# A change to a kernel

A Trainium2 kernel in Tile for eight cores. Each change is traced through the code before it is run; then its result is given, and at the end why.

## The inputs

From the reference program:

~~~python
kernel_name = 'mk_hybrid_d1_jaxref_r8_c8e238'
~~~

The reference program's inputs, by name, type and shape, before any split over the cores:

~~~text
L0_attn_a_x: bfloat16 [4, 512, 256]
L0_attn_a_W_Q: bfloat16 [16, 256, 128]
L0_attn_a_W_K: bfloat16 [16, 256, 128]
L0_attn_a_W_V: bfloat16 [16, 256, 128]
L0_attn_a_W_O: bfloat16 [16, 128, 256]
L0_attn_a_b_Q: bfloat16 [16, 128]
L0_attn_a_b_K: bfloat16 [16, 128]
L0_attn_a_b_V: bfloat16 [16, 128]
L0_attn_a_b_O: bfloat16 [256]
L0_attn_b_Wqa: bfloat16 [256, 64]
L0_attn_b_Wqb: bfloat16 [64, 3072]
L0_attn_b_Wkva: bfloat16 [256, 128]
L0_attn_b_Wkvb: bfloat16 [64, 4096]
L0_attn_b_Wout: bfloat16 [2048, 256]
L0_ffn_conv_w: bfloat16 [256, 2]
L0_ffn_Wq: bfloat16 [256, 128]
L0_ffn_Wk: bfloat16 [256, 128]
L0_ffn_Wv: bfloat16 [256, 256]
L0_ffn_Wg: bfloat16 [256, 256]
L0_ffn_router_w: bfloat16 [16, 16, 2]
L0_ffn_Wout: bfloat16 [256, 256]
~~~

## The kernel

This version passes the check below. Parts that the changes do not touch are left out, as marked.

~~~python
import contextlib
import numpy as np
import ml_dtypes
import concourse.bass as bass
from concourse.libnrt import CoreAddress, get_dma_mask_from_physical, logical_to_physical_core_id
from concourse import mybir
F32 = mybir.dt.float32
BF = mybir.dt.bfloat16
I32 = mybir.dt.int32
AF = mybir.ActivationFunctionType
ALU = mybir.AluOpType
AX = mybir.AxisListType
GROUP = [list(range(8))]
EPS = 1e-5
LO, HI = 1e-25, 1e20
GUARD = mybir.ALL_ENGINES
def eight_engines(mask):
    out, n = 0, 0
    for b in reversed(range(16)):
        if mask >> b & 1 and n < 8:
            out, n = out | 1 << b, n + 1
    assert n == 8
    return out
def input_shard_spec():
    b = ("core_a", "core_b")
    h = ("hbm", None)
    return {
        "L0_attn_a_x": (b, None, None),
        "L0_attn_a_W_Q": ("hbm", None, None),
        "L0_attn_a_W_K": ("hbm", None, None),
        "L0_attn_a_W_V": ("hbm", None, None),
        "L0_attn_a_W_O": ("hbm", None, None),
        "L0_attn_a_b_Q": h,
        "L0_attn_a_b_K": h,
        "L0_attn_a_b_V": h,
    }
def _tables():
    pos = np.arange(512, dtype=np.float64)
    th = 10000.0 ** (-2.0 * np.arange(32) / 64.0)
    ang = pos[:, None] * th[None, :]
    cos = np.repeat(np.cos(ang), 2, axis=1)
    sin = np.repeat(np.sin(ang), 2, axis=1)
    rope = np.zeros((8, 128, 2, 64), np.float32)
    for c in range(8):
        p = 8 * np.arange(64) + c
        rope[c, :64, 0] = cos[p].T
        rope[c, 64:, 0] = cos[p].T
        rope[c, :64, 1] = sin[p].T
        rope[c, 64:, 1] = sin[p].T
    mask = np.zeros((8, 128, 16), np.float32)
    for c in range(8):
        for k in range(128):
            for i in range(16):
                mask[c, k, i] = 1.0 if 8 * (k % 16) + k // 16 <= 8 * i + c else 0.0
    inv = 10000.0 ** (-np.arange(0, 8, 2) / 8.0)
    rel = np.zeros((128, 8), np.float32)
    for ch in range(128):
        f = inv[ch % 4]
        for d in range(4):
            rel[ch, d] = np.cos(d * f)
            rel[ch, 4 + d] = np.sin(d * f)
    ident = np.eye(128, dtype=np.float32)
    hs = np.zeros((128, 2, 128), np.float32)
    for q in range(128):
        for v in range(256):
            if q // 8 == v // 16:
                hs[q, v // 128, v % 128] = 1.0
    st = np.zeros((128, 2, 4, 64), np.float32)
    eb = np.zeros((64, 4, 2, 128), np.float32)
    for v in range(256):
        for t in range(4):
            st[v % 128, v // 128, t, 16 * t + v // 16] = 1.0 / 16.0
            eb[16 * t + v // 16, t, v // 128, v % 128] = 1.0
    eq = np.zeros((64, 4, 128), np.float32)
    for p in range(64):
        for q in range(128):
            if p % 16 == q // 8:
                eq[p, p // 16, q] = 1.0
    lc = np.zeros((64, 65), np.float32)
    for p in range(64):
        for m in range(64):
            lc[p, m] = 1.0 if p % 16 == m % 16 and p // 16 <= m // 16 else 0.0
        lc[p, 64] = (p // 16 + 1) / 2.0
    st = np.concatenate([st, st], axis=3)
    zero = lambda m: np.concatenate([m, np.zeros_like(m)], axis=0)
    eb, eq = np.concatenate([eb, eb], axis=0), zero(eq)
    lc = np.concatenate([np.concatenate([lc[:, :64], lc[:, :64]], axis=1), lc[:, 64:]], axis=1)
    lc = zero(lc)
    lc[64:, 128] = lc[:64, 128]
    return rope, mask, rel, ident, hs, st, eb, lc, eq
def kernel(tc, ins, outs):
    nc = tc.nc
    A = lambda n: ins["L0_attn_a_" + n]
    B = lambda n: ins["L0_attn_b_" + n]
    Fi = lambda n: ins["L0_ffn_" + n]
# ... lines 96 to 115 left out
    ):
        def bank(shape, dt=F32):
            return pp.tile(shape, dt, name="bank", tag="bank")
# ... lines 119 to 121 left out
        mhalf = cp.tile([128, 2], F32, name="mhalf")
        nc.gpsimd.memset(mhalf[:], -0.5)
        warm = cp.tile([1, 1], F32, name="warm")
        nc.gpsimd.memset(warm[:], 0.0)
        x_p = ap.tile([128, 4, 256], BF, name="x_p")
# ... lines 127 to 129 left out
        idf = cp.tile([128, 128], F32, name="idf")
        idb = cp.tile([128, 128], BF, name="idb")
        wq = ap.tile([128, 8, 2, 128], BF, name="wq", tag="wq")
        wk = ap.tile([128, 8, 2, 128], BF, name="wk", tag="wk")
        wv = ap.tile([128, 8, 2, 128], BF, name="wv", tag="wv")
        wo = ap.tile([128, 8, 256], BF, name="wo")
        nc.gpsimd.dma_start(out=idb[:], in_=t_idb[:, :])
        def load_w(w, n, h0, eng=nc.sync):
            eng.dma_start(out=w[:, h0:h0 + 4], in_=A(n)[h0:h0 + 4].rearrange("h (p c) e -> p h c e", c=2))
        b8 = ap.tile([8, 3, 128], BF, name="b8")
        nc.scalar.activation(warm[:], warm[:], AF.Exp)
        sel = ap.tile([128, 1], F32, name="sel")
# ... lines 142 to 148 left out
        dmask = ap.tile([128, 128], F32, name="dmask")
# ... lines 150 to 154 left out
        bo_b = ap.tile([128, 256], BF, name="bo_b")
        nc.sync.dma_start(out=bo_b[:], in_=A("b_O")[None, :].broadcast_to((128, 256)))
        ones_f = cp.tile([128, 1], F32, name="ones_f")
        nc.gpsimd.memset(ones_f[:], 1.0)
        def guard(rc, n):
            ok = sp.tile([128, n], F32, name="g_ok", tag="g_ok")
            cnt = sp.tile([128, 1], F32, name="g_cnt", tag="g_cnt")
            nc.vector.tensor_scalar(ok[:], rc, LO, None, ALU.is_ge)
            nc.vector.scalar_tensor_tensor(ok[:], rc, HI, ok[:], ALU.is_le, ALU.mult)
            nc.vector.tensor_reduce(cnt[:], ok[:], AX.X, ALU.add)
            return cnt
        def guard_flag(cnt, n):
            flag = sp.tile([1, 1], I32, name="g_flag", tag="g_flag")
            ps = bank([1, 1])
            nc.tensor.matmul(ps[:], lhsT=ones_f[:], rhs=cnt[:], start=True, stop=True)
            nc.vector.tensor_scalar(flag[:], ps[:], 128.0 * n, None, ALU.is_lt)
            return flag
        def keep_warm(after, n):
            sh = after.shape
            ps = bank([128, 512])
            v = after if after.dtype == BF else after.bitcast(BF)[:, 1::2]
            w = v.shape[-1]
            rhs = v if w >= 512 else v.unsqueeze(1).broadcast_to((sh[0], 512 // w, w))
            if w > 512:
                rhs = v[:, 0:512]
            for _ in range(n):
                nc.tensor.matmul(ps[:], lhsT=idb[:sh[0]], rhs=rhs, start=True, stop=True)
        eps_t = cp.tile([128, 1], F32, name="eps_t")
        nc.gpsimd.memset(eps_t[:], EPS)
        def layernorm(x3, xn3, P, n, after):
            s6 = sp.tile([P, n, 6], F32, name="s6", tag="s6")
            mv = sp.tile([P, n, 2], F32, name="mv", tag="mv")
            rs = sp.tile([P, n], F32, name="rs", tag="rs")
            sd = sp.tile([P, n], F32, name="sd", tag="sd")
            for t in range(n):
                nc.vector.bn_stats(s6[:, t], x3[:, t])
            for t in range(n):
                nc.vector.bn_aggr(mv[:, t], s6[:, t])
            nc.scalar.activation(sd[:], mv[:, :, 1], AF.Sqrt, bias=eps_t[:P])
            nc.vector.reciprocal(rs[:], sd[:])
            nc.scalar.activation(warm[:], sd[0:1, 0:1], after, scale=0.0)
            for t in range(n):
                nc.vector.tensor_scalar(xn3[:, t], x3[:, t], mv[:, t, 0:1], rs[:, t:t + 1], ALU.subtract, ALU.mult)
        def load_sqrt(after):
            nc.scalar.activation(warm[:], after, AF.Sqrt, scale=0.0)
        s6 = ap.tile([128, 4, 6], F32, name="a_s6")
        mv = ap.tile([128, 4, 2], F32, name="a_mv")
        ve = ap.tile([128, 4], F32, name="a_ve")
        rs = ap.tile([128, 4], F32, name="a_rs")
        rsc = ap.tile([128, 4], F32, name="a_rsc")
        xT = ap.tile([128, 2, 512], BF, name="xT")
        nc.vector.memset(xT[:, 0], 0.0)
        wth = cp.tile([128, 2, 4, 128], BF, name="wth")
        wtl = cp.tile([128, 2, 4, 128], BF, name="wtl")
# ... lines 209 to 211 left out
        for _ in range(7):
            nc.tensor.matmul(ps0[:], lhsT=xT[:, 0, 0:128], rhs=xT[:, 0], start=True, stop=True)
        psx = bank([128, 2, 512], BF)
        for t in range(4):
# ... lines 216 to 219 left out
        for t in range(4):
            nc.vector.bn_stats(s6[:, t], x_p[:, t])
            nc.vector.bn_aggr(mv[:, t], s6[:, t])
            if t % 2:
                tt = slice(t - 1, t + 1)
                nc.vector.tensor_scalar(ve[:, tt], mv[:, tt, 1], EPS, None, ALU.add)
                nc.gpsimd.tensor_tensor(rs[:, tt], ve[:, tt], mhalf[:], ALU.pow)
        mt = ap.tile([128, 4, 4, 32], BF, name="mt")
# ... lines 228 to 236 left out
        mr = ap.tile([128, 512], BF, name="mr")
        nc.vector.tensor_copy(mr[:], psm[:])
        rsB = ap.tile([128, 512], F32, name="rsB")
        CS = {}
        def rstd_pe():
            CS["r"] = ps = bank([128, 512])
            for t in range(4):
                nc.tensor.matmul(ps[:, 128 * t:128 * t + 128], lhsT=rs[:, t:t + 1].broadcast_to((128, 128)), rhs=idf[:], start=True, stop=True)
        def rstd_dve():
            nc.vector.tensor_copy(rsB[:], CS.pop("r")[:])
        ones = ap.tile([128, 128], BF, name="ones")
        nc.gpsimd.memset(ones[:], 1.0)
        cs = ap.tile([128, 3, 8, 128], BF, name="cs")
        cs_hi = {}
        def colsum_pe(n, h0, h1):
            CS[n, h0] = ps = bank([128, 4, 128])
            first = n is None
            for i, w in enumerate((wq, wk) if first else ((wq, wk, wv)[n],)):
                for c in range(2):
                    nc.tensor.matmul(ps[:, i:i + h1 - h0], lhsT=ones[:], rhs=w[:, h0:h1, c], start=(c == 0), stop=(c == 1))
        def colsum_act(n, h0, h1):
            k = 2 if n is None else h1 - h0
            CS["hi", n, h0] = hi = wp.tile([128, 4, 128], BF, name="cs_hi")
            nc.scalar.copy(hi[:, 0:k], CS[n, h0][:, 0:k])
        def colsum_dve(n, h0, h1):
            k = 2 if n is None else h1 - h0
            dst = cs[:, 0:2, 0] if n is None else cs[:, n, h0:h1]
            nc.vector.scalar_tensor_tensor(dst, CS.pop(("hi", n, h0))[:, 0:k], sel[:, 0:1], CS.pop((n, h0))[:, 0:k], ALU.mult, ALU.add)
        def colsum(n, h0, h1):
            for f in (colsum_pe, colsum_act, colsum_dve):
                f(n, h0, h1)
        bT = cp.tile([128, 3, 8], F32, name="bT")
        bvT = ap.tile([128, 8], BF, name="bvT")
        def biases_pe():
            CS["b"] = psb = bank([128, 3, 8], BF)
            for n in range(3):
                nc.tensor.transpose(psb[:, n], b8[:, n], idb[:8, :8])
        def biases_dve():
            psb = CS.pop("b")
            nc.vector.tensor_copy(bT[:], psb[:])
            nc.vector.tensor_copy(bvT[:], psb[:, 2])
        vh = ap.tile([128, 4, 8, 129], BF, name="vh")
        vl = ap.tile([128, 4, 8, 129], BF, name="vl")
        nc.gpsimd.memset(vl[:, :, :, 128:129], 0.0)
        nc.gpsimd.memset(vh[:, :, :, 128:129], 1.0)
        QK = {}
        def qk_main(h):
            QK[h] = pss = [bank([128, 512]), bank([128, 512])]
            for n, w in enumerate((wq, wk)):
                for c in range(2):
                    nc.tensor.matmul(pss[n][:], lhsT=w[:, h, c], rhs=xT[:, c], start=(c == 0), stop=False)
        def qk_mean(h):
            for n in range(2):
                g = slice(32 * n, 32 * n + 3)
                nc.tensor.matmul(QK[h][n][:], lhsT=cs[g, n, h], rhs=mr[g], start=False, stop=True)
            QK["t", h] = [wp.tile([128, 512], F32, name="qf")] + [wp.tile([128, 512], BF, name=nm) for nm in ("qh", "ql", "kh", "kl")]
        def qk_out(h, which):
            pss, (qf, qh, ql, kh, kl) = QK[h], QK["t", h]
            if which == "qf":
                nc.vector.tensor_tensor(qf[:], pss[0][:], rsB[:], ALU.mult)
            elif which == "kh":
                nc.scalar.copy(kh[:], pss[1][:])
            elif which == "qh":
                nc.scalar.activation(qh[:], qf[:], AF.Identity, bias=bT[:, 0, h:h + 1])
            elif which == "kl":
                nc.vector.tensor_tensor(kl[:], pss[1][:], kh[:], ALU.subtract)
            else:
                nc.vector.scalar_tensor_tensor(ql[:], qf[:], bT[:, 0, h:h + 1], qh[:], ALU.add, ALU.subtract)
        def proj_qk(h):
            if h not in QK:
                qk_main(h)
            qk_mean(h)
            for which in ("qf", "kh", "qh", "kl", "ql"):
                qk_out(h, which)
            return QK["t", h][1:]
        def proj_v(g):
            pss = [bank([128, 4, 128]) for t in range(4)]
            hh = slice(4 * g, 4 * g + 4)
            for t in range(4):
                for c in range(2):
                    nc.tensor.matmul(pss[t][:], lhsT=xT[:, c, 128 * t:128 * t + 128], rhs=wv[:, hh, c], start=(c == 0), stop=False)
            for t in range(4):
                gr = slice(32 * t, 32 * t + 3)
                nc.tensor.matmul(pss[t][:], lhsT=mr[gr, 128 * t:128 * t + 128], rhs=cs[gr, 2, hh], start=False, stop=True)
            for t in range(4):
                nc.scalar.activation(vh[:, t, hh, 0:128], pss[t][:], AF.Identity, scale=rs[:, t:t + 1])
                nc.vector.scalar_tensor_tensor(vl[:, t, hh, 0:128], pss[t][:], rs[:, t:t + 1], vh[:, t, hh, 0:128], ALU.mult, ALU.subtract)
        zh = ap.tile([128, 8, 4, 128], BF, name="zh")
        zl = ap.tile([128, 8, 4, 128], BF, name="zl")
        at_a = (0, 4, 8, 7)
        blk = {(j, q): at_a[j] + q - j for j in range(4) for q in range(j, 4)}
        def scores(qh, ql, kh, kl):
            pf = wp.tile([128, 10, 128], F32, name="pf")
            ph = wp.tile([128, 10, 128], BF, name="ph")
            pl = wp.tile([128, 10, 128], BF, name="pl")
# ... lines 332 to 350 left out
        rcA = ap.tile([128, 8, 4], F32, name="rcA")
        def weighted(h, ph, pl):
            rc = rcA[:, h]
            zn = wp.tile([128, 4, 128], F32, name="zn")
            znh = wp.tile([128, 4, 128], BF, name="znh")
            znl = wp.tile([128, 4, 128], BF, name="znl")
            for half in range(2):
                pz = bank([128, 2, 129])
                for qq in range(2):
# ... lines 360 to 364 left out
                    for n, (p, v, b, j) in enumerate(seq):
                        nc.tensor.matmul(pz[:, qq], lhsT=p[:, b], rhs=v[:, j, h], start=(n == 0), stop=(n == len(seq) - 1))
                r2 = slice(2 * half, 2 * half + 2)
                nc.vector.reciprocal(rc[:, r2], pz[:, :, 128])
                nc.vector.tensor_tensor(zn[:, r2], pz[:, :, 0:128], rc[:, r2].unsqueeze(2).broadcast_to((128, 2, 128)), ALU.mult)
            nc.scalar.copy(znh[:], zn[:])
            nc.gpsimd.tensor_tensor(znl[:], zn[:], znh[:], ALU.subtract)
            return znh, znl
        def transp(h, znh, znl):
            if h < 7:
                pt = bank([128, 2, 4, 128], BF)
                pts = [pt[:, 0], pt[:, 1]]
            else:
                pts = [bank([128, 4, 128], BF)[:] for _ in range(2)]
            for p, z in zip(pts, (znh, znl)):
                for q in range(4):
                    nc.tensor.transpose(p[:, q], z[:, q], idb[:])
            if h < 7:
                nc.scalar.copy(zh[:, h], pts[0])
                nc.scalar.copy(zl[:, h], pts[1])
            else:
                for k in (slice(0, 2), slice(2, 4)):
                    nc.scalar.copy(zh[:, h, k], pts[0][:, k])
                nc.vector.tensor_copy(zl[:, h], pts[1])
        xr = ap.tile([128, 4, 256], F32, name="xr")
        bo2 = ap.tile([128, 256], F32, name="bo2")
        def bias_rows():
            ps = bank([128, 256])
            for h in range(8):
                nc.tensor.matmul(ps[:], lhsT=bvT[:, h:h + 1].broadcast_to((128, 128)), rhs=wo[:, h], start=(h == 0), stop=(h == 7))
            nc.vector.scalar_tensor_tensor(bo2[:], bo_b[:], 0.5, ps[:], ALU.mult, ALU.add)
            nc.vector.tensor_copy(bo_h[:], bo2[:])
            nc.gpsimd.tensor_tensor(bo_l[:], bo2[:], bo_h[:], ALU.subtract)
            for t in range(2):
                nc.vector.scalar_tensor_tensor(xr[:, t], x_p[:, t], 0.5, bo2[:], ALU.mult, ALU.add)
        bo_h = ap.tile([128, 256], BF, name="bo_h")
        bo_l = ap.tile([128, 256], BF, name="bo_l")
        half = ap.tile([128, 128], BF, name="half")
        nc.vector.tensor_scalar(half[:], idb[:], 0.5, None, ALU.mult)
        def rows_in(qs):
            for q in qs:
                for e, r in ((half, x_p[:, q]), (idb, bo_h[:]), (idb, bo_l[:])):
                    nc.tensor.matmul(po[q][:], lhsT=e[:], rhs=r, start=False, stop=False)
        po = [None] * 4
        def outproj(heads, qs=range(4)):
            for q in qs:
                if po[q] is None:
                    po[q] = bank([128, 256])
                for h in heads:
                    for zz in (zh, zl):
                        nc.tensor.matmul(po[q][:], lhsT=zz[:, h, q], rhs=wo[:, h], start=(h == 0 and zz is zh), stop=(h == 7 and zz is zl))
        cw = cp.tile([128, 2, 2], F32, name="cw")
        rd = cp.tile([128, 256], F32, name="rd")
        wr = cp.tile([128, 2, 16], F32, name="wr")
        wvc = cp.tile([128, 2, 256], F32, name="wvc")
        vm = cp.tile([128, 2, 16], F32, name="vm")
        wvh = cp.tile([128, 2, 256], BF, name="wvh")
        wvl = cp.tile([128, 2, 256], BF, name="wvl")
        lcb = cp.tile([128, 128], BF, name="lcb")
        def ffn_prep():
# ... lines 425 to 444 left out
            for c in range(2):
                wb = wr[:, c].unsqueeze(1).broadcast_to((128, 4, 16))
                for rep in range(2):
                    places = slice(4 * rep, 4 * rep + 28, 9)
                    hi = wth[:, c].rearrange("p t (s h) -> p (t s) h", h=16)[:, places]
                    lo = wtl[:, c].rearrange("p t (s h) -> p (t s) h", h=16)[:, places]
                    nc.vector.tensor_copy(hi, wb)
                    nc.vector.tensor_tensor(lo, wb, hi, ALU.subtract)
        def safe_a():
            V, M, T = nc.vector, nc.tensor.matmul, nc.tensor.transpose
            SA = 1.0 / float(np.sqrt(128.0))
            neg = wp.tile([128, 128], F32, name="neg", tag="znl")
# ... lines 457 to 461 left out
            with tc.For_i(0, 8) as h:
                one = bass.ds(h, 1)
                qk = []
                wh = wp.tile([128, 3, 128], BF, name="wh", tag="qh")
                for n, w in enumerate((wq, wk)):
# ... lines 467 to 469 left out
                    for c in range(2):
                        M(ps[:], lhsT=wh[:, c], rhs=xT[:, c], start=(c == 0), stop=False)
                    g = slice(32 * n, 32 * n + 3)
                    M(ps[:], lhsT=wh[g, 2], rhs=mr[g], start=False, stop=True)
                    f = wp.tile([128, 512], F32, name="sq%d" % n, tag="qf")
                    V.tensor_tensor(f[:], ps[:], rsB[:], ALU.mult)
# ... lines 476 to 479 left out
                vf = wp.tile([128, 4, 128], F32, name="vf", tag="ph")
                wf = wp.tile([128, 256], F32, name="wf", tag="znh")
                V.tensor_tensor(vf[:], vh[:, :, one, 0:128].rearrange("p t o e -> p t (o e)"), vl[:, :, one, 0:128].rearrange("p t o e -> p t (o e)"), ALU.add)
                V.tensor_copy(wf[:], wo[:, one].rearrange("p o f -> p (o f)"))
                zn = wp.tile([128, 4, 128], F32, name="szn", tag="zn")
                zT = wp.tile([128, 4, 128], F32, name="szT", tag="zn")
                for q in range(4):
                    n = 128 * (q + 1)
                    mx, l = (sp.tile([128, 1], F32, name=nm) for nm in ("mx", "sl"))
                    P = wp.tile([128, 512], F32, name="sP", tag="pf")
                    PT = wp.tile([128, 4, 128], F32, name="sPT", tag="pl")
                    ps = bank([128, 512])
                    M(ps[:, 0:n], lhsT=qf[:, n - 128:n], rhs=kf[:, 0:n], start=True, stop=True)
                    V.tensor_copy(P[:, 0:n], ps[:, 0:n])
                    V.tensor_tensor(P[:, n - 128:n], P[:, n - 128:n], neg[:], ALU.add)
# ... lines 495 to 497 left out
                    V.tensor_reduce(l[:], P[:, 0:n], AX.X, ALU.add)
                    V.reciprocal(l[:], l[:])
                    pt = bank([128, 4, 128])
                    for j in range(q + 1):
# ... lines 502 to 511 left out
                for q in range(4):
                    pw = bank([128, 256])
                    M(pw[:], lhsT=zT[:, q], rhs=wf[:], start=True, stop=True)
                    V.tensor_tensor(snd[:, q], snd[:, q], pw[:], ALU.add)
        EN = mybir.EngineType
        P, Z, qk = {}, {}, {}
# ... lines 518 to 542 left out
        fq = cp.tile([128, 2, 128], BF, name="fq")
        fk = cp.tile([128, 2, 128], BF, name="fk")
        fks = cp.tile([128, 2, 128], BF, name="fks")
        fv = cp.tile([128, 2, 256], BF, name="fv")
        fg = cp.tile([128, 2, 256], BF, name="fg")
        cwb = cp.tile([128, 2, 2], BF, name="cwb")
        rwb = cp.tile([128, 256, 2], BF, name="rwb")
# ... lines 550 to 553 left out
        fo = cp.tile([128, 2, 256], BF, name="fo")
# ... lines 555 to 560 left out
        rel = cp.tile([128, 8], F32, name="rel")
        nc.sync.dma_start(out=rel[:], in_=t_rel[:, :])
        hs = cp.tile([128, 2, 128], F32, name="hs")
        nc.sync.dma_start(out=hs[:], in_=t_hs[:, :, :])
        st = cp.tile([128, 2, 4, 128], BF, name="st")
        nc.sync.dma_start(out=st[:], in_=t_st[:, :, :, :])
        eb = cp.tile([128, 4, 2, 128], BF, name="eb")
        nc.sync.dma_start(out=eb[:], in_=t_eb[:, :, :, :])
        eq = cp.tile([128, 4, 128], BF, name="eq")
        nc.sync.dma_start(out=eq[:], in_=t_eq[:, :, :])
        lc = cp.tile([128, 129], F32, name="lc")
        nc.sync.dma_start(out=lc[:], in_=t_lc[:, :])
        wqa = cp.tile([128, 2, 64], BF, name="wqa")
        nc.sync.dma_start(out=wqa[:], in_=B("Wqa").rearrange("(p c) r -> p c r", c=2))
        wkva = cp.tile([128, 2, 128], BF, name="wkva")
        nc.sync.dma_start(out=wkva[:], in_=B("Wkva").rearrange("(p c) r -> p c r", c=2))
        wqb = cp.tile([64, 16, 192], BF, name="wqb")
        nc.sync.dma_start(out=wqb[:], in_=B("Wqb").rearrange("r (h e) -> r h e", h=16))
        wkvb = cp.tile([64, 16, 256], BF, name="wkvb")
        nc.sync.dma_start(out=wkvb[:], in_=B("Wkvb").rearrange("r (h e) -> r h e", h=16))
        wob = cp.tile([128, 16, 256], BF, name="wob")
        nc.sync.dma_start(out=wob[:], in_=B("Wout").rearrange("(h e) f -> e h f", h=16))
        pid = nc.sync.partition_id()
        rope = cp.tile([128, 2, 64], F32, name="rope")
        nc.sync.dma_start(out=rope[:], in_=t_rope[bass.ds(pid, 1)].rearrange("o p k i -> (o p) k i"))
        cosb = cp.tile([128, 64], BF, name="cosb")
        nc.gpsimd.tensor_copy(cosb[:], rope[:, 0])
        mask = cp.tile([128, 16], BF, name="mask")
# ... lines 589 to 632 left out
        rcv = cp.tile([64, 8, 256], F32, name="rcv")
# ... lines 634 to 637 left out
        x1 = cp.tile([128, 2, 256], F32, name="x1")
# ... lines 639 to 643 left out
        wqT = cp.tile([128, 16, 64], BF, name="wqT")
        wkT = cp.tile([128, 16, 2, 64], BF, name="wkT")
# ... lines 646 to 657 left out
        wqp = cp.tile([64, 8, 2, 64], BF, name="wqp")
        wqs = cp.tile([64, 8, 2, 64], BF, name="wqs")
# ... lines 660 to 667 left out
        wks = cp.tile([128, 2, 64], BF, name="wks")
# ... lines 669 to 677 left out
        wqn = bp.tile([64, 8, 2, 64], BF, name="wqn")
        vo = bp.tile([128, 8, 256], BF, name="vo")
        def nope_weights():
            pss = []
            for g in range(2):
                ps = bank([64, 8, 64])
                for h in range(8):
                    nc.tensor.matmul(ps[:, h], lhsT=wqT[:, 8 * g + h], rhs=wkT[:, 8 * g + h, 0], start=True, stop=True)
                pss.append(ps)
            return pss
        def nope_copy(pss):
            for g, ps in enumerate(pss):
                nc.scalar.copy(wqn[:, 4 * g:4 * g + 4].rearrange("p a b c -> p (a b) c"), ps[:])
        def value_out(gs):
            pss = []
            for g in gs:
                ps = bank([128, 2, 256])
                pss.append((g, ps))
                for m in range(2):
                    for par in range(2):
                        h = 2 * (2 * g + m) + par
                        nc.tensor.matmul(ps[64 * par:64 * par + 64, m], lhsT=wkT[:, h, 1], rhs=wob[:, h], start=True, stop=True)
            return pss
        def value_out_copy(pss):
            for g, ps in pss:
                nc.scalar.copy(vo[:, 2 * g:2 * g + 2], ps[:])
        def ffn(xin, xout, last, flag=None, redo=None):
            V, S, G, M = nc.vector, nc.scalar, nc.gpsimd, nc.tensor.matmul
            t128 = lambda dt, nm, w=256: fp.tile([128, 2, w], dt, name=nm)
            xn, a, u, hf = (t128(F32, n) for n in ("f_xn", "f_a", "f_u", "f_hf"))
            hh, hl = t128(BF, "f_hh"), t128(BF, "f_hl")
            layernorm(xin[:], xn[:], 128, 2, AF.Tanh)
            keep_warm(xin[:, 1], 6 if last else 4)
            if flag is not None:
                with tc.If(nc.values_load(flag[:], engines=GUARD, min_val=0, max_val=1)):
# ... lines 713 to 718 left out
            for c in range(2):
                S.activation(a[:, c], pt[c][:], AF.Identity, scale=cw[:, c, 1:2])
                V.scalar_tensor_tensor(a[:, c, 64:256], pt[c][:, 0:192], cw[:, c, 0:1], a[:, c, 64:256], ALU.mult, ALU.add)
            if last:
                keep_warm(xin[:, 1], 3)
                keep_warm(a[:, 0], 4)
            else:
                pno = nope_weights()
                pvo = value_out((2, 3))
# ... lines 728 to 732 left out
            for c in range(2):
                V.tensor_tensor(hl[:, c], hf[:, c], hh[:, c], ALU.subtract)
            if not last:
                nope_copy(pno)
                value_out_copy(pvo[:1])
            pq, pk, pks = (bank([128, 256]) for _ in range(3))
            pd = bank([128, 2, 64])
            def router(c, n, x):
                for t in range(4):
                    xt = x[:, c, 64 * t:64 * t + 64]
                    M(pd[:, 0], lhsT=wth[:, c, t], rhs=xt, start=(c + n + t == 0), stop=(c == 1 and n == 1 and t == 3))
                    if n == 0:
                        M(pd[:, 0], lhsT=wtl[:, c, t], rhs=xt, start=False, stop=False)
            def into(p, w, c, n, x):
                M(p[:], lhsT=w[:, c], rhs=x[:, c], start=(c + n == 0), stop=(c == 1 and n == 1))
            for n, x in enumerate((hh, hl)):
                for c in range(2):
# ... lines 750 to 754 left out
            for c in range(2):
                into(pks, fks, c, 1, hl)
            def proj(dst, w_hi, w_lo=None, lo=True, after=None):
                prods = [(w_hi, hh)] + ([(w_hi, hl)] if lo else []) + ([(w_lo, hh)] if w_lo is not None else [])
                k, end = 0, 2 * len(prods) - 1
                for c in range(2):
                    for w, x in prods:
                        M(dst, lhsT=w(c), rhs=x[:, c], start=(k == 0), stop=(k == end))
                        k += 1
                        if k == 2 and after:
                            after()
            sb = sp.tile([128, 64], BF, name="f_sb")
# ... lines 767 to 769 left out
            def signs():
                for t in range(4):
                    M(psg[:, 64 * t:64 * t + 64], lhsT=eq[:, t], rhs=sb[:], start=True, stop=True)
            proj(pv[:, 0], lambda c: wvh[:, c, 0:128], lambda c: wvl[:, c, 0:128], after=signs)
            proj(pv[:, 1], lambda c: wvh[:, c, 128:256], lambda c: wvl[:, c, 128:256])
            uq, q4 = (fp.tile([128, 256], F32, name=n) for n in ("f_uq", "f_q4"))
            sg = fp.tile([128, 256], BF, name="f_sg")
# ... lines 777 to 779 left out
            pr = fp.tile([128, 640], F32, name="f_pr")
            pa = bank([128, 2, 256])
            for d in (1, 2, 3):
                kds.append(fp.tile([128, 64 * (4 - d)], F32, name="f_kd%d" % d))
                kss.append(fp.tile([128, 64 * (4 - d)], F32, name="f_ks%d" % d))
            def turn(d, swapped):
                dst, src = (kss[d - 1], pks) if swapped else (kds[d - 1], pk)
                S.activation(dst[:], src[:, 0:64 * (4 - d)], AF.Identity, scale=rel[:, (4 if swapped else 0) + d:(4 if swapped else 0) + d + 1])
                if swapped:
                    G.tensor_tensor(kds[d - 1][:], kds[d - 1][:], kss[d - 1][:], ALU.add)
# ... lines 790 to 792 left out
            V.tensor_tensor(pr[:, 0:256], q4[:], pk[:], ALU.mult)
            turn(1, True)
            S.copy(sg[:], psg[:])
            turn(2, True)
            turn(3, False)
            turn(3, True)
            for d in (1, 2, 3):
                w = 64 * (4 - d)
                sss.append(fp.tile([128, w], BF, name="f_ss%d" % d))
                V.tensor_tensor(sss[-1][:], sg[:, 0:w], sg[:, 64 * d:256], ALU.mult)
            vs = t128(F32, "f_vs")
            S.copy(vs[:, 0], pv[:, 0])
            S.copy(vs[:, 1], pv[:, 1])
            if not last:
                value_out_copy(pvo[1:])
            for c in range(2):
                M(pa[:, c], lhsT=hs[:, c], rhs=pr[:, 0:256], start=True, stop=True)
            M(pd[:, 1], lhsT=lcb[:], rhs=sb[:], start=True, stop=True)
            p1, pb = bank([128, 2, 192]), bank([128, 2, 192])
            def gate(d):
                V.scalar_tensor_tensor(kds[d - 1][:], sss[d - 1][:], 0.0, kds[d - 1][:], ALU.is_gt, ALU.mult)
            def prod(d):
                V.tensor_tensor(pr[:, off[d]:off[d] + 64 * (4 - d)], q4[:, 64 * d:256], kds[d - 1][:], ALU.mult)
            gate(1)
            gate(2)
            prod(1)
            gate(3)
            prod(2)
            prod(3)
            for p, at in ((p1, 256), (pb, 448)):
                for c in range(2):
                    M(p[:, c], lhsT=hs[:, c], rhs=pr[:, at:at + 192], start=True, stop=True)
            ab, s2, cnt, w0 = (sp.tile([128, 64], F32, name="f_w%d" % n) for n in range(4))
            S.activation(ab[:], pd[:, 0], AF.Abs)
            S.activation(ab[:], ab[:], AF.Exp, scale=-0.5)
            S.activation(cnt[:], pd[:, 1], AF.Identity, scale=2.0)
            pg = bank([128, 2, 256])
            for m in range(2):
                proj(pg[:, m], lambda c: fg[:, c, 128 * m:128 * m + 128], lo=not last)
            ug, og = t128(F32, "f_ug"), t128(F32, "f_og")
            if not last:
                pvo = value_out((0, 1))
            rt = float(np.sqrt(2048.0 * EPS))
            G.tensor_scalar(s2[:], ab[:], rt, rt, ALU.mult, ALU.add)
            G.tensor_tensor(cnt[:], cnt[:], sb[:], ALU.mult)
            G.tensor_scalar(cnt[:], cnt[:], lc[:, 128:129], None, ALU.add)
            G.tensor_tensor(cnt[:], cnt[:], s2[:], ALU.mult)
            G.tensor_tensor(w0[:], cnt[:], cnt[:], ALU.mult)
            ob, tm = t128(F32, "f_ob"), t128(F32, "f_tm", 384)
            for c in range(2):
                V.tensor_tensor(ob[:, c], pa[:, c], vs[:, c], ALU.mult)
            V.tensor_tensor(tm[:, :, 0:192], p1[:], vs[:, :, 0:192], ALU.mult)
            V.tensor_tensor(ob[:, :, 64:256], ob[:, :, 64:256], tm[:, :, 0:192], ALU.add)
            early, late = slice(0, 128), slice(128, 256)
            sqs = [t128(BF, "f_sqh")]
            S.activation(sqs[0][:, :, early], ob[:, :, early], AF.Square)
            S.activation(ug[:], pg[:], AF.Tanh, scale=0.25)
            if not last:
                sq = t128(F32, "f_sq")
                sqs.append(t128(BF, "f_sql"))
                G.tensor_tensor(sq[:, :, early], ob[:, :, early], ob[:, :, early], ALU.mult)
                G.tensor_tensor(sqs[1][:, :, early], sq[:, :, early], sqs[0][:, :, early], ALU.subtract)
            V.tensor_tensor(tm[:, :, 192:320], pb[:, :, 0:128], vs[:, :, 0:128], ALU.mult)
            V.tensor_tensor(tm[:, :, 320:384], pb[:, :, 128:192], vs[:, :, 0:64], ALU.mult)
            V.tensor_tensor(ob[:, :, 128:256], ob[:, :, 128:256], tm[:, :, 192:320], ALU.add)
            V.tensor_tensor(ob[:, :, 192:256], ob[:, :, 192:256], tm[:, :, 320:384], ALU.add)
            if last:
                V.tensor_tensor(sqs[0][:, :, late], ob[:, :, late], ob[:, :, late], ALU.mult)
            else:
                S.activation(sqs[0][:, :, late], ob[:, :, late], AF.Square)
                V.tensor_tensor(sq[:, :, late], ob[:, :, late], ob[:, :, late], ALU.mult)
                V.tensor_tensor(sqs[1][:, :, late], sq[:, :, late], sqs[0][:, :, late], ALU.subtract)
            load_sqrt(ab[0:1, 0:1])
            V.scalar_tensor_tensor(ug[:], ug[:], 1.0, pg[:], ALU.add, ALU.mult)
            G.tensor_tensor(og[:], ob[:], ug[:], ALU.mult)
            pw = bank([128, 64])
            for first, n_warm in ((0, 2), (2, 3 if last else 1)):
                keep_warm(tm[:, 0, 0:256], n_warm)
                for n, x in enumerate(sqs):
                    for c in range(2):
                        for t in (first, first + 1):
                            M(pw[:], lhsT=st[:, c, t], rhs=x[:, c, 64 * t:64 * t + 64], start=(n + c + t == 0), stop=(n == len(sqs) - 1 and c == 1 and t == 3))
            keep_warm(sqs[0][:, 1], 5 if last else 6)
            wv_, rs = (sp.tile([128, 64], F32, name=n) for n in ("f_wv", "f_rs"))
            rsb = sp.tile([128, 64], BF, name="f_rsb")
            V.tensor_tensor(wv_[:], pw[:], w0[:], ALU.add)
            sd = sp.tile([128, 64], F32, name="f_sd")
            S.activation(sd[:], wv_[:], AF.Sqrt)
            if not last:
                value_out_copy(pvo)
            if last:
                with nc.allow_low_precision(reason="the matmul that follows takes it in bf16"):
                    V.reciprocal(rsb[:], sd[:])
            else:
                V.reciprocal(rs[:], sd[:])
                V.tensor_copy(rsb[:], rs[:])
            rows = slice(0, 64) if last else slice(0, 128)
            if not last:
                V.tensor_tensor(rsb[64:128], rs[64:128], rsb[64:128], ALU.subtract)
            yh = t128(BF, "f_yh")
            ys = [yh]
            po = [bank([128, 256]) for t in range(2)]
            pbc = [bank([128, 2, 128]) for t in range(2)]
            for t in range(4):
                for c in range(2):
                    M(pbc[t // 2][:, c, 64 * (t % 2):64 * (t % 2) + 64], lhsT=eb[rows, t, c], rhs=rsb[rows], start=True, stop=True)
            keep_warm(sqs[0][:, 1], 1 if last else 3)
            half = lambda x, t: x[:, :, 128 * t:128 * t + 128]
            if last:
                for t in range(2):
                    V.tensor_tensor(half(yh, t), half(og, t), pbc[t][:], ALU.mult)
            else:
                yf, yl = t128(F32, "f_yf"), t128(BF, "f_yl")
                ys.append(yl)
                for t in range(2):
                    V.tensor_tensor(half(yf, t), half(og, t), pbc[t][:], ALU.mult)
                    S.copy(half(yh, t), half(yf, t))
                for t in range(2):
                    V.tensor_tensor(half(yl, t), half(yf, t), half(yh, t), ALU.subtract)
            for t in range(2):
                for n, y in enumerate(ys):
                    for c in range(2):
                        M(po[t][:], lhsT=y[:, c, 128 * t:128 * t + 128], rhs=fo[:, c], start=(n + c == 0), stop=(n == len(ys) - 1 and c == 1))
            for t in range(2):
                V.scalar_tensor_tensor(xout[:, t], po[t][:], 0.25, xin[:, t], ALU.mult, ALU.add)
        x2 = bp.tile([128, 2, 256], F32, name="x2")
        with tc.manual_schedule(engines={EN.PE, EN.DVE, EN.Activation}):
            ffn(x1, x2, 0)
        xn = wp.tile([128, 2, 256], BF, name="b_xn")
        xT = bp.tile([128, 2, 256], BF, name="b_xT")
        kown = cp.tile([128, 4, 64], BF, name="kown")
        kt1 = wp.tile([128, 4, 64], F32, name="kt1")
        kt2 = wp.tile([128, 4, 64], F32, name="kt2")
        qa = bp.tile([64, 256], BF, name="qa")
        rb = lambda s, k, n: rope[s, k].unsqueeze(1).broadcast_to((s.stop - s.start, n, 64))
        hi64 = slice(64, 128)
        k1 = cp.tile([128, 8, 4, 64], BF, name="k1")
        qE = bp.tile([128, 16, 8, 16], BF, name="qE")
        qO = bp.tile([128, 16, 8, 16], BF, name="qO")
        perm = lambda ap: ap.rearrange("p a (j i) -> p j a i", i=16)
        pairs = lambda ap: ap.unsqueeze(1).broadcast_to((128, 8, 64))
        QB = {}
        def q_pe(b):
            QB[b] = [bank([128, 8, 64]) for _ in range(3)]
            for dst, w in zip(QB[b], (wqp, wqs, wqn)):
                for a in range(8):
                    nc.tensor.matmul(dst[:, a], lhsT=w[:, a].rearrange("p b c -> p (b c)"), rhs=qa[:, 64 * b:64 * b + 64], start=True, stop=True)
        def q_raw(b):
            QB[b].append(wp.tile([128, 8, 64], BF, name="q_t0"))
            nc.scalar.copy(QB[b][3][:], QB[b][0][:])
        def q_nope(b, par):
            nc.scalar.copy((qE, qO)[par][0:64, 4 * b:4 * b + 4], perm(QB[b][2][64 * par:64 * par + 64]))
        def q_sin(b):
            QB["s", b] = t2 = wp.tile([128, 8, 64], BF, name="q_t2")
            nc.vector.tensor_tensor(t2[:], QB[b][1][:], rb(slice(0, 128), 1, 8), ALU.mult)
        def q_cos(b):
            QB["c", b] = t1 = wp.tile([128, 8, 64], BF, name="q_t1")
            if len(QB[b]) == 4:
                nc.vector.tensor_tensor(t1[:], QB[b][3][:], pairs(cosb[:]), ALU.mult)
            else:
                nc.vector.tensor_tensor(t1[:], QB[b][0][:], rb(slice(0, 128), 0, 8), ALU.mult)
        def q_rope(b, par):
            p = slice(64 - 64 * par, 128 - 64 * par)
            (nc.gpsimd, nc.vector)[par].tensor_tensor(
                (qE, qO)[par][64:128, 4 * b:4 * b + 4], perm(QB["c", b][p]), perm(QB["s", b][p]), ALU.add)
        kE = bp.tile([128, 4, 4, 8, 16], BF, name="kE")
        ca = bp.tile([128, 4, 4, 65], BF, name="ca")
        nc.gpsimd.memset(ca[:, :, :, 64:65], 1.0)
        oT = bp.tile([128, 8, 4, 64], BF, name="oT")
        SB = 1.0 / float(np.sqrt(192.0))
        x3 = bp.tile([128, 2, 256], F32, name="x3")
        first = (0, 4, 8, 7)
        on = {}
        negm = bp.tile([128, 16], BF, name="negm")
        nc.gpsimd.tensor_scalar(negm[:], mask[:], -1.0, 1e30, ALU.add, ALU.mult)
        def k_cp(b):
            nc.vector.tensor_copy(kE[:, b], k1[:, :, b].rearrange("p c (j i) -> p j c i", i=16))
        def k_pe(b):
            QB["k", b] = pc = bank([128, 4, 64], BF)
            for j in range(4):
                nc.tensor.transpose(pc[:, j], kE[0:64, b, j].rearrange("p c i -> p (c i)"), idb[:64, :64])
        def k_ca(b):
            nc.vector.tensor_copy(ca[:, b, :, 0:64], QB["k", b][:])
        GROUPS = ((0, (0,)), (4, (1, 3)), (8, (2,)))
        SP, Ps = {}, {}
        def S_pe(n):
            b, par = divmod(n, 2)
            SP[n] = []
            for at, js in GROUPS:
                ps = bank([128, 4, 8, 16])
                k = 0
                for j in js:
                    last = j in (1, 2)
                    nc.tensor.matmul(
                        ps[:, k:k + 4 - j], lhsT=kE[:, b, j].rearrange("p c i -> p (c i)"),
                        rhs=(qE, qO)[par][:, 4 * b + j:4 * b + 4], start=True, stop=last,
                    )
                    if not last:
                        nc.tensor.matmul(ps[:, k], lhsT=idb[:], rhs=negm[:].unsqueeze(1).broadcast_to((128, 8, 16)), start=False, stop=True)
                    k += 4 - j
                SP[n].append((ps, at, k))
        def S_exp(n):
            Ps[n] = P = wp.tile([128, 10, 8, 16], BF, name="P%d" % (n % 2))
            for ps, at, k in SP.pop(n):
                nc.scalar.activation(P[:, at:at + k], ps[:, 0:k], AF.Exp, scale=SB)
        def S_mask(n):
            for j in (1, 2):
                p = Ps[n][:, first[j]]
                nc.vector.tensor_tensor(p, p, mask[:].unsqueeze(1).broadcast_to((128, 8, 16)), ALU.mult)
        def PV_pe(n):
            P, b = Ps.pop(n), n // 2
            SP["o", n] = po = bank([128, 4, 65])
            for jq in range(4):
                for k, j in enumerate(range(jq, -1, -1)):
                    nc.tensor.matmul(po[:, jq], lhsT=P[:, first[j] + jq - j].rearrange("p a i -> p (a i)"), rhs=ca[:, b, j], start=(k == 0), stop=(k == jq))
        def PV_dve(n):
            po, rc = SP.pop(("o", n)), rcB[:, n]
            nc.vector.reciprocal(rc, po[:, :, 64])
            on[n] = wp.tile([128, 4, 64], BF, name="on%d" % (n % 2))
            nc.vector.tensor_tensor(on[n][:], po[:, :, 0:64], rc.unsqueeze(2).broadcast_to((128, 4, 64)), ALU.mult)
        def b_transp_pe(b):
            SP["t", b] = pto = bank([128, 4, 8, 16], BF)
            for par in range(2):
                for jq in range(4):
                    nc.tensor.transpose(pto[64 * par:64 * par + 64, jq].rearrange("p h i -> p (h i)"), on[2 * b + par][:, jq], idb[:])
        def b_transp_dve(b):
            nc.vector.tensor_copy(oT[:, :, b].rearrange("p h (j i) -> p j h i", i=16), SP.pop(("t", b))[:])
        def b_out(t):
            pf_ = bank([128, 256])
            for a in range(8):
                nc.tensor.matmul(pf_[:], lhsT=oT[:, a, 2 * t:2 * t + 2].rearrange("p b i -> p (b i)"), rhs=vo[:, a], start=(a == 0), stop=(a == 7))
            nc.vector.tensor_tensor(x3[:, t], pf_[:], x2[:, t], ALU.add)
        rcB = bp.tile([128, 8, 4], F32, name="rcB")
        def safe_b():
            V, M, T = nc.vector, nc.tensor.matmul, nc.tensor.transpose
            neg = wp.tile([128, 128], F32, name="b_neg")
            mb = wp.tile([128, 8, 16], BF, name="b_mb", tag="s_q")
# ... lines 1030 to 1033 left out
            with tc.For_i(0, 4) as b:
                one = bass.ds(b, 1)
                cab = wp.tile([128, 4, 65], BF, name="s_ca")
                V.tensor_copy(cab[:], ca[:, one].rearrange("p o j c -> p (o j) c"))
                for par in range(2):
                    kk, qq = kE, (qE, qO)[par]
                    kb = wp.tile([128, 4, 128], BF, name="s_k")
                    qb = wp.tile([128, 4, 128], BF, name="s_q")
                    V.tensor_copy(kb[:], kk[:, one].rearrange("p o j c i -> p (o j) (c i)"))
                    V.tensor_copy(qb[:], qq[:, bass.ds(4 * b, 4)].rearrange("p j a i -> p j (a i)"))
                    ob = wp.tile([128, 4, 64], BF, name="s_on%d" % par, tag="on%d" % par)
                    on["safe", par] = ob
                    for q in range(4):
                        n = 128 * (q + 1)
                        mx, l = (sp.tile([128, 1], F32, name=nm) for nm in ("mx", "sl"))
                        P = wp.tile([128, 512], F32, name="s_P")
                        PT = wp.tile([128, 4, 128], BF, name="s_PT")
                        ps = bank([128, 512])
                        M(ps[:, 0:n], lhsT=qb[:, q], rhs=kb[:, 0:q + 1].rearrange("p j k -> p (j k)"), start=True, stop=True)
                        V.tensor_copy(P[:, 0:n], ps[:, 0:n])
                        V.tensor_tensor(P[:, n - 128:n], P[:, n - 128:n], neg[:], ALU.add)
# ... lines 1055 to 1062 left out
                        for j in range(q + 1):
                            M(pz[:], lhsT=PT[:, j], rhs=cab[:, j], start=(j == 0), stop=(j == q))
                        V.reciprocal(l[:], pz[:, 64:65])
                        V.tensor_scalar(ob[:, q], pz[:, 0:64], l[:], None, ALU.mult)
                pto = bank([128, 4, 8, 16], BF)
# ... lines 1068 to 1073 left out
        with tc.manual_schedule(engines={EN.PE, EN.DVE, EN.Activation}):
# ... lines 1075 to 1133 left out
            for n in range(8):
                if n < 6:
                    S_pe(n + 2)
                PV_pe(n)
                if n % 2 == 0 and n:
                    b_transp_pe(n // 2 - 1)
                if 2 <= n < 7:
                    S_mask(n + 1)
                PV_dve(n)
                if n % 2 == 0 and n:
                    b_transp_dve(n // 2 - 1)
                if n == 1:
# ... lines 1146 to 1174 left out
        x4 = bp.tile([128, 2, 256], BF, name="x4")
        fin = [cp.tile([128, 8, 256], BF, name="fin%d" % t) for t in range(2)]
        pid = nc.partition_id(engines=[mybir.EngineType.SP, mybir.EngineType.Activation])
        with tc.manual_schedule(engines={EN.PE, EN.DVE, EN.Activation}):
            ffn(x3, x4, 1, flag_b, safe_b)
        pieces = [(0, slice(0, 32)), (0, slice(32, 64)), (0, slice(64, 128)), (1, slice(0, 64)), (1, slice(64, 96)), (1, slice(96, 128))]
        with tc.collective(replica_groups=GROUP, shared_outs=[f[:] for f in fin], sems=6) as cc:
            for arm in tc.SwitchCoreId([mybir.EngineType.Pool]):
# ... lines 1183 to 1186 left out
                if rank:
                    for k, (t, p) in enumerate(pieces):
                        cc.remote_dma(fin[t][p, rank], x4[p, t], remote_sem=cc.sems[k],
                                      pid=zero.pnc, routing_id=arm.pa.rid, dma_engine_mask=mask)
                else:
                    cc.wait_entry_barrier(synchronizes=[f[:] for f in fin])
                    for k, (t, p) in enumerate(pieces):
                        cc.wait_inc(cc.sems[k], 56, acquire=[fin[t][p, 1:8]])
        rows_of = out.rearrange("t (i c) f -> t i c f", c=8)
        with tc.If(pid == 0):
            for h in range(2):
                nc.scalar.dma_start(out=rows_of[h::2, :, 0].rearrange("t i f -> i t f"), in_=x4[64 * h:64 * h + 64])
            for k, (t, p) in enumerate(pieces):
                b, i = divmod(128 * t + p.start, 64)
                (nc.scalar if k in (1, 5) else nc.sync).dma_start(
                    out=rows_of[b, i:i + p.stop - p.start, 1:8], in_=fin[t][p, 1:8])
        b_stack.close()
~~~

## The check

Each version is built for the chip and then run in the instruction-level simulator with its race detector on. The run must end, and the outputs must be finite and agree with the reference within bounds. A version can fail by a data race, a semaphore race, a deadlock, NaN or inf, wrong values, a read of memory that it has not written, or a refusal by the build. The simulator fills memory that was never written with NaN and refuses most reads of bytes that still belong to an earlier tile. Tile gives a tile its slot at its first write; tiles of one tag take their slots in the order in which the code first writes them, while other ready work may be reordered; a deadlock over slots is found when the kernel is built.

## Change 1, to the kernel above

~~~diff
--- before.py
+++ after.py
@@ -871,22 +871,31 @@
                 for n, x in enumerate(sqs):
                     for c in range(2):
                         for t in (first, first + 1):
+                            if last:
+                                for s in (slice(0, 64), slice(64, 128)):
+                                    at = 64 * t + s.start // 2
+                                    M(pw[s, 0:32], lhsT=st[:, c, t, s], rhs=x[:, c, at:at + 32], start=(c + t == 0), stop=(c == 1 and t == 3))
+                                continue
                             M(pw[:], lhsT=st[:, c, t], rhs=x[:, c, 64 * t:64 * t + 64], start=(n + c + t == 0), stop=(n == len(sqs) - 1 and c == 1 and t == 3))
             keep_warm(sqs[0][:, 1], 5 if last else 6)
             wv_, rs = (sp.tile([128, 64], F32, name=n) for n in ("f_wv", "f_rs"))
             rsb = sp.tile([128, 64], BF, name="f_rsb")
-            V.tensor_tensor(wv_[:], pw[:], w0[:], ALU.add)
+            wide = slice(0, 32 if last else 64)
+            if last:
+                for s in (slice(0, 64), slice(64, 128)):
+                    V.tensor_tensor(wv_[s, wide], pw[s, wide], w0[s, s.start // 2:s.start // 2 + 32], ALU.add)
+            else:
+                V.tensor_tensor(wv_[:], pw[:], w0[:], ALU.add)
             sd = sp.tile([128, 64], F32, name="f_sd")
-            S.activation(sd[:], wv_[:], AF.Sqrt)
+            S.activation(sd[:, wide], wv_[:, wide], AF.Sqrt)
             if not last:
                 value_out_copy(pvo)
             if last:
                 with nc.allow_low_precision(reason="the matmul that follows takes it in bf16"):
-                    V.reciprocal(rsb[:], sd[:])
+                    V.reciprocal(rsb[:, wide], sd[:, wide])
             else:
                 V.reciprocal(rs[:], sd[:])
                 V.tensor_copy(rsb[:], rs[:])
-            rows = slice(0, 64) if last else slice(0, 128)
             if not last:
                 V.tensor_tensor(rsb[64:128], rs[64:128], rsb[64:128], ALU.subtract)
             yh = t128(BF, "f_yh")
@@ -895,7 +904,9 @@
             pbc = [bank([128, 2, 128]) for t in range(2)]
             for t in range(4):
                 for c in range(2):
-                    M(pbc[t // 2][:, c, 64 * (t % 2):64 * (t % 2) + 64], lhsT=eb[rows, t, c], rhs=rsb[rows], start=True, stop=True)
+                    for s in (slice(0, 64), slice(64, 128)) if last else (slice(0, 128),):
+                        at = 64 * (t % 2) + (s.start // 2)
+                        M(pbc[t // 2][:, c, at:at + wide.stop], lhsT=eb[s, t, c], rhs=rsb[s, wide], start=True, stop=True)
             keep_warm(sqs[0][:, 1], 1 if last else 3)
             half = lambda x, t: x[:, :, 128 * t:128 * t + 128]
             if last:
~~~

### Trace

**Step 1. The hunks in order.**
- Hunk 1a: with `last`, each matmul into `pw` (tag `bank`, [128, 64] fp32) becomes two: output `pw[s, 0:32]`, stationary `st[:, c, t, s]`, moving `x[:, c, at:at + 32]`, with `s` the lower or upper 64 partitions.
- Hunk 1b: `wide` is 0:32 with `last`, otherwise 0:64. The add into `wv_` splits by partition half and reads `w0` at column `s.start // 2`.
- Hunk 1c: the Sqrt and the reciprocal use `wide`, and `rows` is removed.
- Hunk 2: the matmuls into `pbc[t // 2]` loop over `s`, two halves with `last`, one full slice otherwise, with `at` and `wide.stop` as the output columns.
- No semaphore, pool tag or tile shape is altered.

**Step 2. Do the `pw` matmuls add the right things?**
With `last`, `sqs` has one entry, so n is 0 throughout. Pass `first`=0 visits (c,t) = (0,0), (0,1), (1,0), (1,1). Pass `first`=2 visits (0,2), (0,3), (1,2), (1,3).
- First trip: `pw[0:64, 0:32]` takes x columns 0:32, and `pw[64:128, 0:32]` takes 32:64.
- Middle trip, c=0, t=2: columns 128:160 and 160:192.
- Last trip, c=1, t=3: columns 192:224 and 224:256, with stop.

`np.concatenate([st, st], axis=3)` makes stationary columns 64:128 a copy of 0:64. Row 64+16t+h therefore holds head h of block t for tokens 32 to 63 of that block. Both operands are BF with K=128 and M=64.

**Step 3. Does the second start flag wipe the first half?**
Both matmuls of c=0, t=0 carry start. The Trainium skill's PSUM page says a start clears bits over the bank times the 32-partition quadrants written. The first writes quadrants 0 and 1, the second 2 and 3, so neither clears the other's bits. Later matmuls have start false and add in their own quadrants. The two outputs are column tiles at 0 and 64 on disjoint partitions, with the same full 128 rows of the array. `value_out` uses the same `ps[64 * par:64 * par + 64, m]` form, and that page states that different column tiles may access one bank. The `keep_warm` calls between them write a bank of their own. This place is sound.

**Step 4. Does `w0` hold the needed data in partitions 64 to 127?**
The upper half reads `w0[64:128, 32:64]`. `w0` is the square of `cnt`, which comes from `pd[:, 1]`, `sb`, `lc[:, 128:129]` and `s2`.
- `pd[:, 0]` uses `wth`. With rep=1, `places` is slice(4, 32, 9), giving 4, 13, 22, 31, that is t=0 with s=4, t=1 with s=5, and so on: columns 64+16t. The upper rows copy the lower ones.
- `pd[:, 1]` uses `lcb`, whose fill is in a left-out line. The `lc` table repeats its first 64 columns, zeroes rows 64 to 127 and copies column 128 down.
- The writer of `sb` is also left out, but its tile has 128 partitions and `cnt` multiplies by all of it.

The non-last call already uses `rs[64:128]` from the same chain for its residual, so the duplication is a needed property of it. All 64 columns of `w0` are written by `G.tensor_tensor(w0[:], cnt[:], cnt[:], ALU.mult)`.

**Step 5. The narrowed vector and scalar operands.**
`V.tensor_tensor(wv_[s, wide], pw[s, wide], w0[...])` has one PSUM and one SBUF input, both starting at partition 0 or both at 64. The two-PSUM-input rule and the rule on two SBUF inputs in different quadrants are not touched. The two adds write `wv_[0:64, 0:32]` and `wv_[64:128, 0:32]`, which together are exactly what Sqrt reads. Sqrt writes `sd[:, 0:32]`, the reciprocal reads it and writes `rsb[:, 0:32]`. Columns 32:64 of `wv_`, `sd` and `rsb` stay unwritten; does anything read them? The only later reader with `last` is `rhs=rsb[s, wide]`, columns 0:32. The reads of `rsb[64:128]` over full width are under `if not last`. No unwritten byte is read. `pw[:, 32:64]` is not read either.

**Step 6. The `pbc` arithmetic.**
Without `last`, `s` is slice(0, 128), `at` is 64*(t%2) and `wide.stop` is 64, the former call. With `last`:
- t=0: s=0:64 writes columns 0:32, s=64:128 writes 32:64.
- t=1: columns 64:96 and 96:128 of `pbc[0]`.
- t=3: the same columns of `pbc[1]`.

`eb` was doubled by `np.concatenate([eb, eb], axis=0)`, so `eb[64:128]` spreads the upper rows to the same value channels. Tokens 32:64 of each block come from the upper half of `rsb`. All 128 columns per c are written before `half(og, t)` is multiplied by `pbc[t][:]`. Each element is written once with start, so cleared bits cost nothing. The values, taken in order, are right.

**Step 7. Which part of the array do the `pbc` matmuls occupy?**
`lhsT=eb[s, t, c], rhs=rsb[s, wide]` has K=64. The Trainium skill's TensorE page takes the array row from where the operands start in SBUF. So s=0:64 is row tile 0 and s=64:128 is row tile 64, both in the 64-row mode. Formerly only `rows = slice(0, 64)` was used with `last` (one row tile), and 0:128 otherwise (the full array).

Trip t=0, c=0 issues row tile 0 into `pbc[0][:, 0, 0:32]`, then at once row tile 64 into `pbc[0][:, 0, 32:64]`. `bank([128, 2, 128])` is 256 fp32, 1 KiB, so both lie in one 2 KiB bank, and both have M=128, so all four quadrants are shared. Disjoint columns do not separate them. The pattern repeats for c=1 and t=1, then for t=2 and t=3 in `pbc[1]`: eight such pairs.

**Step 8. Does anything order the two row tiles?**
Both instructions are on the tensor queue with no wait between them. The builder gives two tensor instructions on one bank queue order only. The PSUM page says that different row tiles may not access one bank at the same time, that software must synchronise them, and that such writes from one tiling mode into one bank × quadrant were measured to raise the collision error at four or more fp32 columns. Here there are 32. Start and completion in program order does not help, because matmuls in distinct row groups run concurrently a few nanoseconds apart. Each pair's rhs, `rsb`, is ready from the same reciprocal, so no data dependency spaces them. `manual_schedule` keeps the written order on PE, which places the two tiles next to each other.

The rest of the kernel shows the contrast: `proj_v` uses rows 32*t with `pss[t]`, and `qk_mean` uses rows 32*n with `QK[h][n]`, one bank per row tile. In those, the earlier K=128 matmul is full height and not another row tile of the same mode. `q_pe` reads `qa` only at rows 0 to 63. So the changed `pbc` loop is the only printed place with two row tiles in one bank.

**Step 9. Weighing.**
The split of `pw`, the narrowed chain, the duplicated tables and the token indexing all hold, and no build rule is seen to be broken. The fault met first is the pair of unordered writes from row tiles 0 and 64 into each `pbc` bank in the last ffn, present on every schedule because nothing stands between them. The forecast is a PSUM bank conflict reported as a data race. What remains open is whether the detector models row tiles; if it does not, the values would agree.

Verdict before the run: it fails with a data race (chance of passing: 22 in 100).

### Result

The version failed with a data race.

~~~text
concourse.bass_interp.WorkerRaceCondition: Worker process crashed during simulation: 1 (exit code 1), 2 (exit code 1), 3 (exit code 1), 4 (exit code 1), 5 (exit code 1), 6 (exit code 1), 7 (exit code 1), 8 (exit code 1)
Worker 1 raised bass_rust.PsumBankConflict: PSUM bank conflict (core 0): PE WRITE(bank_2974) and the earlier PE WRITE(bank_2974) both use PSUM bank 1, partitions 0-31, and nothing orders them: the earlier instruction is PE instruction #2412 and engine PE is only synchronized with PE instructions through #2400. PSUM collision: two Tensor Engine matmuls from different row tiles (stationary operands at SBUF partitions 0 and 64, tiling mode 64x128) write the same PSUM bank quadrant (partitions 0-127 and 0-127) without ordering. The PE array runs different row tiles of one tiling mode concurrently; [cut]
Prior Instruction I-2976 :  PE Matmult wait:S[DVE_88]>=469 out=[dt.float32@bank_2974_set:[[256, 128], [1, 32]]] in=[dt.bfloat16@f_rsb_2965_set:[[64, 64], [1, 32]], dt.bfloat16@eb_354_set:[[1024, 64], [1, 128]]] start_tensor_calc=True stop_tensor_calc=True tile_size=(64, 128) tile_position=(0, 0) ldweights=False  layer=timed_kernel
Current Instruction I-2977 :  PE Matmult out=[dt.float32@bank_2974_set+32:[[256, 128], [1, 32]]] in=[dt.bfloat16@f_rsb_2965_set+4096:[[64, 64], [1, 32]], dt.bfloat16@eb_354_set+65536:[[1024, 64], [1, 128]]] start_tensor_calc=True stop_tensor_calc=True tile_size=(64, 128) tile_position=(64, 0) ldweights=False  layer=timed_kernel
Prior Instruction Traceback:
File "kernel.py", line 1190, in kernel
ffn(x3, x4, 1, flag_b, safe_b)
File "kernel.py", line 909, in ffn
M(pbc[t // 2][:, c, at:at + wide.stop], lhsT=eb[s, t, c], rhs=rsb[s, wide], start=True, stop=True)
~~~

## Trying a fix

Steps 7 and 8 found this: instructions I-2976 and I-2977, the t=0, c=0 pair in `pbc[0]` (`bank_2974`), use row tiles 0 and 64 and write columns 0:32 and +32 of one bank. Here each row tile can have its own bank; the two `pbc` banks suffice if split by partition half.

~~~diff
--- before.py
+++ after.py
@@ -906,11 +906,12 @@
                 for c in range(2):
                     for s in (slice(0, 64), slice(64, 128)) if last else (slice(0, 128),):
-                        at = 64 * (t % 2) + (s.start // 2)
-                        M(pbc[t // 2][:, c, at:at + wide.stop], lhsT=eb[s, t, c], rhs=rsb[s, wide], start=True, stop=True)
+                        k, at = (s.start // 64, 32 * t) if last else (t // 2, 64 * (t % 2))
+                        M(pbc[k][:, c, at:at + wide.stop], lhsT=eb[s, t, c], rhs=rsb[s, wide], start=True, stop=True)
             keep_warm(sqs[0][:, 1], 1 if last else 3)
             half = lambda x, t: x[:, :, 128 * t:128 * t + 128]
             if last:
-                for t in range(2):
-                    V.tensor_tensor(half(yh, t), half(og, t), pbc[t][:], ALU.mult)
+                for k in range(2):
+                    part = lambda x: x[:].rearrange("p c (t s i) -> p (c t) s i", s=2, i=32)[:, :, k]
+                    V.tensor_tensor(part(yh), part(og), pbc[k][:].rearrange("p c (t i) -> p (c t) i", i=32), ALU.mult)
             else:
                 yf, yl = t128(F32, "f_yf"), t128(BF, "f_yl")
~~~

With `last`, bank k receives only row tile 64*k: four blocks of 32 columns fill its 128 columns per c. The two multiplies pick tokens 64*t + 32*k + i, so together they write all of `yh`. The bank count stays at two. The new risks are the regrouped views, whose c and t steps merge (256 = 4 * 64), and a wrong value hidden behind the race; both look small. Chance of passing: 88 in 100.

The patched version passed the check.

The pass confirms the cure: each `pbc` bank of the last ffn now takes one row tile, and the split of `pw` with its narrowed chain stays. No order is added between the row tiles. The dependences change: both multiplies need columns written at t=3, and each `po[t]` needs both multiplies, where the first half once needed only t=0 and t=1. The regrouped views were tested only together with the bank choice, and the patched version was not run on a chip.

## Why change 1 failed

The rule comes from the Trainium skill's PSUM page: matmuls from different row tiles of one tiling mode may not write one PSUM bank and quadrant at once, and software has to keep them apart. Before the change, `rows = slice(0, 64)` kept every `pbc` write of the last ffn in one row tile, and the first ffn used the full array.

A chip would be harmed too: the page reports measured error 1004 at four or more fp32 columns per matmul, and here there are 32. This kernel on a chip: not run.

The trace in hindsight. The forecast was right. Steps 7 and 8 decided it and hold: four t times two c gives eight pairs in the last ffn.

Step 9's doubt whether the detector models row tiles is settled: it does, and it names the tiling mode and both start partitions. Its remark that the values would agree fits the pass of the patched version, which does the same arithmetic with the results placed in other columns.

Step 4 rested on left-out lines for the fill of `lcb` and the writer of `sb`. The patched version keeps the split of `pw` and the read of `w0` in partitions 64 to 127, and its outputs passed within the check's bounds, which bears those two readings out. Step 8's "only printed place" does not cover the lines left out.

To carry over. When matmuls with fewer than 128 contraction rows take their operands from different partition groups, as here where the columns were divided over two halves, work out each one's row tile from the operands' start partition, and check that two row tiles of one mode do not write the same PSUM bank and quadrant unordered, even at disjoint columns. Where the results allow it, index the banks by row tile and regroup the columns in the reader.
